# A change to a kernel

A Trainium2 kernel in Tile. Each change is traced through the code before it is run; then its result is given, and at the end why.

## The kernel

This version passes the check below. Parts that the changes do not touch are left out, as marked.

~~~python
from contextlib import ExitStack
import concourse.bass as bass
import concourse.tile as tile
from concourse import mybir
from concourse._compat import with_exitstack
F32 = mybir.dt.float32
AF = mybir.ActivationFunctionType
ALU = mybir.AluOpType
AX = mybir.AxisListType
PSUM = bass.MemoryType.PSUM
DRAM = bass.MemoryType.DRAM
H = W = 56
L = H * W
C = 192
CP = 96
D1 = 576
CH = 448
NCH = L // CH
TT = 112
WS, SHIFT, NH, HD = 7, 3, 6, 32
PT_ = WS * 2 * WS
DI, NS, R = 384, 16, 12
ND = DI // 128
NG = 2
@with_exitstack
def model(ctx: ExitStack, tc: tile.TileContext, a: dict, out: bass.AP, debug=None):
    nc = tc.nc
    B = out.shape[0]
    const = ctx.enter_context(tc.tile_pool(name="const", bufs=1))
    dram = ctx.enter_context(tc.tile_pool(name="dram", bufs=1, space=DRAM))
    def load_const(pool, name, eng=None):
        t = pool.tile(list(a[name].shape), F32, name=name + "_sb")
        (eng or nc.sync).dma_start(out=t, in_=a[name])
        return t
    ident = load_const(const, "ident")
    gmat = load_const(const, "gmat")
    eps5 = const.tile([128, 1], F32, name="eps5")
    nc.vector.memset(eps5, 1e-5)
    stats0 = const.tile([CP, B, 2, 2], F32, name="stats0")
    ext = [dram.tile([D1, TT], F32, name=f"ext{i}") for i in range(2)]
    qv_d = [dram.tile([L, D1], F32, name=f"qv{b}") for b in range(B)]
    o_d = [[dram.tile([L, D1], F32, name=f"o{i}_{b}") for b in range(B)] for i in range(2)]
    x2_d = [dram.tile([C, L], F32, name=f"x2_{b}") for b in range(B)]
    x3_d = [dram.tile([C, L], F32, name=f"x3_{b}") for b in range(B)]
    z_d = [dram.tile([128, ND, L], F32, name=f"z{b}") for b in range(B)]
    xc_d = [dram.tile([128, ND, L], F32, name=f"xc{b}") for b in range(B)]
    dt_d = [dram.tile([128, L], F32, name=f"dt{b}") for b in range(B)]
    bc_d = [dram.tile([128, L], F32, name=f"bc{b}") for b in range(B)]
    def blocks(ap):
        return ap.rearrange("(k p) l -> p k l", p=CP)
    def group_stats(x, sp, ps, mean_out, rstd_out):
        st = sp.tile([CP, 2, NCH, 6], F32, name="gn_st")
        mv = sp.tile([CP, 2, 2], F32, name="gn_mv")
        for k in range(2):
            for j in range(NCH):
                nc.vector.bn_stats(out=st[:, k, j, :], in_=x[:, k, j * CH : (j + 1) * CH])
            nc.vector.bn_aggr(out=mv[:, k, :], in_=st[:, k].rearrange("p j s -> p (j s)"))
        pm = ps.tile([128, 512], F32, name="ps_gn", tag="ps")
        nc.tensor.matmul(pm[:CP, 0:2], gmat, mv[:, :, 0], start=True, stop=True)
        nc.vector.tensor_copy(mean_out, pm[:CP, 0:2])
        dm = sp.tile([CP, 2], F32, name="gn_dm")
# ... lines 62 to 64 left out
        pv = ps.tile([128, 512], F32, name="ps_gn", tag="ps")
        nc.tensor.matmul(pv[:CP, 0:2], gmat, dm, start=True, stop=True)
        sd = sp.tile([CP, 2], F32, name="gn_sd")
        nc.scalar.activation(sd, pv[:CP, 0:2], AF.Sqrt, bias=eps5[:CP])
        nc.vector.reciprocal(rstd_out, sd)
    def normalize(dst, src, mean, rstd):
        nc.vector.tensor_scalar(dst, src, mean, rstd, ALU.subtract, ALU.mult)
    with tc.tile_pool(name="rpe", bufs=2) as rp, tc.tile_pool(name="rpe_ps", bufs=2, space=PSUM) as rps:
        pos = load_const(rp, "pos")
        slope = load_const(rp, "slope")
        nc.vector.tensor_scalar(slope, slope, 0.0, 1.0, ALU.max, ALU.min)
        nc.vector.tensor_scalar(slope, slope, 1.0 - 0.95, 0.95, ALU.mult, ALU.add)
        zeros = rp.tile([CP, W - 1], F32, name="zeros")
        nc.vector.memset(zeros, 0.0)
        decay = rp.tile([CP, 6, TT], F32, name="decay")
        nc.vector.memset(decay, 1.0)
        for c in range(6):
            nc.vector.tensor_tensor_scan(
                decay[:, c, W : 2 * W - 1],
                slope[:, c : c + 1].to_broadcast([CP, W - 1]),
                zeros,
                1.0,
                ALU.mult,
                ALU.add,
            )
            nc.vector.tensor_copy(decay[:, c, 0 : W - 1], decay[:, c, 2 * W - 2 : W - 1 : -1])
        for i in range(2):
            w0, b0 = load_const(rp, f"t{i}_w0"), load_const(rp, f"t{i}_b0")
            ws, bs = load_const(rp, f"t{i}_ws"), load_const(rp, f"t{i}_bs")
            wo, bo = load_const(rp, f"t{i}_wo"), load_const(rp, f"t{i}_bo")
            h = rp.tile([32, TT], F32, name="rpe_h")
            nc.vector.tensor_scalar(h, pos, w0, b0, ALU.mult, ALU.add)
            nc.vector.tensor_scalar_max(h, h, 0.0)
            for j in range(3):
                ph = rps.tile([128, 512], F32, name="ps_rpe")
                nc.tensor.matmul(ph[:32, :TT], ws[:, j, :], h, start=True, stop=True)
                h = rp.tile([32, TT], F32, name="rpe_h")
                nc.vector.tensor_scalar(h, ph[:32, :TT], bs[:, j : j + 1], 0.0, ALU.add, ALU.max)
            ea = rp.tile([CP, 6, TT], F32, name="rpe_ea")
            for c in range(6):
                pa = rps.tile([128, 512], F32, name="ps_rpe")
                nc.tensor.matmul(pa[:CP, :TT], wo[:, c * CP : (c + 1) * CP], h, start=True, stop=True)
                nc.vector.scalar_tensor_tensor(
                    ea[:, c, :], pa[:CP, :TT], bo[:, c : c + 1], decay[:, c, :], ALU.add, ALU.mult
                )
            nc.gpsimd.dma_start(out=blocks(ext[i]), in_=ea)
    with (
        tc.tile_pool(name="qv_w", bufs=1) as wp,
        tc.tile_pool(name="qv", bufs=2) as sp,
        tc.tile_pool(name="qv_ps", bufs=2, space=PSUM) as ps,
        tc.tile_pool(name="qv_ps4", bufs=6, space=PSUM) as ps4,
    ):
        wqv = wp.tile([CP + 1, 2, 2 * D1], F32, name="wqv")
        nc.sync.dma_start(out=wqv[:CP, 0, :], in_=a["wqv"][0:CP])
        nc.sync.dma_start(out=wqv[:, 1, :], in_=a["wqv"][CP : 2 * CP + 1])
        for b in range(B):
            x = sp.tile([CP, 2, L], F32, name="x0")
            nc.sync.dma_start(out=x, in_=blocks(a["x"][b]))
            group_stats(x, sp, ps, stats0[:, b, :, 0], stats0[:, b, :, 1])
            xn = sp.tile([CP + 1, 2, L], F32, name="xn0")
# ... lines 125 to 127 left out
            for g in range(NCH):
                qv = sp.tile([TT, 4, D1], F32, name="qv")
                for t in range(4):
                    tok = slice((4 * g + t) * TT, (4 * g + t + 1) * TT)
                    sl = sp.tile([TT, 2 * D1], F32, name="sl", bufs=3)
                    for n in range(3):
                        pq = ps4.tile([TT, 384], F32, name="ps_qv")
# ... lines 135 to 142 left out
    NB = min(4, B)
    TC = 24
    G = NB * (H // 2)
    with (
        tc.tile_pool(name="tz", bufs=3) as sp,
        tc.tile_pool(name="tz_t", bufs=1) as tp,
        tc.tile_pool(name="tz_ps", bufs=8, space=PSUM) as ps,
    ):
        tm = [tp.tile([TT, TC, TT], F32, name=f"tm{i}") for i in range(3)]
# ... lines 152 to 154 left out
        for b0 in range(0, B, NB):
            for ax in range(2):
                def view(d, half, c0):
                    if ax == 0:
                        v = d.rearrange("(h w u) c -> u h w c", h=H, u=2)
                        return v[half, :, :, c0 : c0 + CP]
                    v = d.rearrange("(h u w) c -> u w h c", u=2, w=W)
                    return v[half, :, :, c0 : c0 + CP]
                for c0 in range(0, D1, CP):
                    x = sp.tile([TT, G, CP], F32, name="tzx")
# ... lines 165 to 170 left out
                    for c1 in range(0, CP, TC):
# ... lines 172 to 179 left out
                        for c2 in range(0, TC, 4):
                            po = ps.tile([TT, 4, G], F32, name="ps_tz")
# ... lines 182 to 197 left out
    with (
        tc.tile_pool(name="l1_w", bufs=1) as wp,
        tc.tile_pool(name="l1", bufs=2) as sp,
        tc.tile_pool(name="l1_ps", bufs=5, space=PSUM) as ps,
        tc.tile_pool(name="l1_pss", bufs=1, space=PSUM) as pss,
    ):
        w_p, p_b = load_const(wp, "w_p"), load_const(wp, "p_b")
        w_o, o_b = load_const(wp, "w_o"), load_const(wp, "o_b")
        w_qkv = wp.tile([CP + 1, 2, 3 * C], F32, name="w_qkv")
# ... lines 207 to 210 left out
        bias = wp.tile([PT_, NH, WS, 2, WS], F32, name="bias")
# ... lines 212 to 220 left out
        bmask = wp.tile([PT_, 4, 6, PT_], F32, name="bmask")
# ... lines 222 to 227 left out
        for b in range(B):
            x = sp.tile([CP, 2, L], F32, name="x1")
            nc.sync.dma_start(out=x, in_=blocks(a["x"][b]))
            xn = sp.tile([CP + 1, 2, L], F32, name="xn1", bufs=1)
            for k in range(2):
                normalize(xn[:CP, k], x[:, k], stats0[:, b, k, 0:1], stats0[:, b, k, 1:2])
            for j in range(NCH):
                tok = slice(j * CH, (j + 1) * CH)
                ot = []
                for i in range(2):
                    o = sp.tile([TT, 4, D1], F32, name=f"ot{i}")
                    nc.sync.dma_start(out=o, in_=o_d[i][b][tok, :].rearrange("(t p) c -> p t c", p=TT))
                    ot.append(o)
                s = sp.tile([CP, 6, CH], F32, name="s", bufs=1)
                for c in range(6):
                    col = slice(c * CP, (c + 1) * CP)
                    pp = ps.tile([128, 512], F32, name="ps1", tag="ps")
# ... lines 245 to 248 left out
                    gate = sp.tile([CP, CH], F32, name="gate")
                    nc.scalar.activation(gate, pp[:CP, :CH], AF.Silu, bias=p_b[:, c : c + 1])
                    pt = ps.tile([128, 512], F32, name="ps1", tag="ps")
# ... lines 252 to 261 left out
                for m in range(2):
                    py = ps.tile([128, 512], F32, name="ps1", tag="ps")
# ... lines 264 to 276 left out
            mr = sp.tile([CP, 2, 2], F32, name="mr1")
            group_stats(x, sp, ps, mr[:, :, 0], mr[:, :, 1])
            xr = sp.tile([CP + 1, 2, 4, H, 2 * WS], F32, name="xn1", bufs=1)
# ... lines 280 to 294 left out
            for wh in range(H // WS):
                rows = slice(wh * WS, (wh + 1) * WS)
                n = WS * W
                qk = sp.tile([CP, 4, 4, PT_], F32, name="qk")
                for m in range(4):
                    pq = ps.tile([128, 512], F32, name="ps1", tag="ps")
# ... lines 301 to 304 left out
                oT = sp.tile([CP, 2, 4, PT_], F32, name="oT")
                for p in range(4):
                    win = [xr[: CP + k, k, p, rows, :].rearrange("p i j -> p (i j)") for k in range(2)]
                    kind = 2 * (wh == 7) + (p == 3)
                    pv = ps.tile([128, 512], F32, name="ps1", tag="ps")
# ... lines 310 to 315 left out
                    v = sp.tile([PT_, C], F32, name="v")
                    nc.scalar.copy(v, pv[:PT_, :C])
                    pS = pss.tile([PT_, 3, 512], F32, name="ps_s")
# ... lines 319 to 328 left out
                    S = sp.tile([PT_, 6, PT_], F32, name="S", bufs=3)
# ... lines 330 to 337 left out
                    mx = sp.tile([PT_, 6], F32, name="mx")
# ... lines 339 to 341 left out
                    sm = sp.tile([PT_, 6], F32, name="sm")
# ... lines 343 to 345 left out
                    ST = sp.tile([PT_, 6, PT_], F32, name="ST")
                    for g in range(2):
                        pt = ps.tile([128, 512], F32, name="ps1", tag="ps")
# ... lines 349 to 355 left out
                    po = ps.tile([128, 512], F32, name="ps1", tag="ps")
# ... lines 357 to 371 left out
                for m in range(2):
                    py = ps.tile([128, 512], F32, name="ps1", tag="ps")
# ... lines 374 to 391 left out
    with (
        tc.tile_pool(name="l2_w", bufs=1) as wp,
        tc.tile_pool(name="l2", bufs=2) as sp,
        tc.tile_pool(name="l2_ps", bufs=8, space=PSUM) as ps,
    ):
        cw2, cb2 = load_const(wp, "cw2"), load_const(wp, "cb2")
        cw3, cb3 = load_const(wp, "cw3"), load_const(wp, "cb3")
        w_in, w_xdt, w_xbc = load_const(wp, "w_in"), load_const(wp, "w_xdt"), load_const(wp, "w_xbc")
        dg2 = wp.tile([CP, 2, 9, CP], F32, name="dg2")
        for k in range(2):
            for t in range(9):
                nc.vector.tensor_scalar_mul(dg2[:, k, t, :], ident[:CP, :CP], cw2[:, k, t : t + 1])
        dg3 = wp.tile([128, ND, 9, 128], F32, name="dg3")
        for d in range(ND):
            for t in range(9):
                nc.vector.tensor_scalar_mul(dg3[:, d, t, :], ident, cw3[:, d, t : t + 1])
        xp2 = wp.tile([CP, 2, H + 2, W + 2], F32, name="xp2")
        xp3 = wp.tile([128, ND, H + 2, W + 2], F32, name="xp3")
        nc.gpsimd.memset(xp2, 0.0)
        nc.gpsimd.memset(xp3, 0.0)
        def conv(psum, diag, src, j):
            for t in range(9):
                dy, dx = divmod(t, 3)
                nc.tensor.matmul(
                    psum, diag[:, t, :], src[:, 8 * j + dy : 8 * j + dy + 8, dx : dx + W], start=t == 0, stop=t == 8
                )
        for b in range(B):
            x = sp.tile([CP, 2, L], F32, name="x2", bufs=1)
            nc.sync.dma_start(out=x, in_=blocks(x2_d[b]))
            mr = sp.tile([CP, 2, 2], F32, name="mr2")
            group_stats(x, sp, ps, mr[:, :, 0], mr[:, :, 1])
            for k in range(2):
                normalize(
# ... lines 425 to 429 left out
            for j in range(NCH):
                tok = slice(j * CH, (j + 1) * CH)
                for k in range(2):
                    py = ps.tile([128, 512], F32, name="ps2", tag="ps")
                    conv(py[:CP, :CH], dg2[:, k], xp2[:, k], j)
                    nc.vector.scalar_tensor_tensor(
                        x[:, k, tok], py[:CP, :CH], cb2[:, k : k + 1], x[:, k, tok], ALU.add, ALU.add
                    )
            nc.gpsimd.dma_start(out=blocks(x3_d[b]), in_=x)
            if debug:
                nc.sync.dma_start(out=blocks(debug["x3"][b]), in_=x)
            mr = sp.tile([CP, 2, 2], F32, name="mr3")
            group_stats(x, sp, ps, mr[:, :, 0], mr[:, :, 1])
            xn = sp.tile([CP, 2, L], F32, name="xn3", bufs=1)
            for k in range(2):
                normalize(xn[:, k], x[:, k], mr[:, k, 0:1], mr[:, k, 1:2])
            for j in range(NCH):
                tok = slice(j * CH, (j + 1) * CH)
                zt = sp.tile([128, ND, CH], F32, name="zt")
                for m in range(2 * ND):
                    pz = ps.tile([128, 512], F32, name="ps2", tag="ps")
                    for k in range(2):
                        nc.tensor.matmul(
                            pz[:, :CH], w_in[:, k, m * 128 : (m + 1) * 128], xn[:, k, tok], start=k == 0, stop=k == 1
                        )
                    if m < ND:
# ... lines 456 to 458 left out
                        )
                    else:
                        nc.scalar.activation(zt[:, m - ND, :], pz[:, :CH], AF.Silu)
                nc.gpsimd.dma_start(out=z_d[b][:, :, tok], in_=zt)
            dtr = sp.tile([128, L], F32, name="dtr", bufs=1)
            bcr = sp.tile([128, L], F32, name="bcr", bufs=1)
            for j in range(NCH):
                tok = slice(j * CH, (j + 1) * CH)
                xc = sp.tile([128, ND, CH], F32, name="xct")
                for d in range(ND):
                    pc = ps.tile([128, 512], F32, name="ps2", tag="ps")
                    conv(pc[:, :CH], dg3[:, d], xp3[:, d], j)
                    nc.scalar.activation(xc[:, d, :], pc[:, :CH], AF.Silu, bias=cb3[:, d : d + 1])
                nc.gpsimd.dma_start(out=xc_d[b][:, :, tok], in_=xc)
                for w, dst in ((w_xdt, dtr), (w_xbc, bcr)):
                    pr = ps.tile([128, 512], F32, name="ps2", tag="ps")
                    for d in range(ND):
                        nc.tensor.matmul(pr[:, :CH], w[:, d, :], xc[:, d, :], start=d == 0, stop=d == ND - 1)
                    nc.vector.tensor_copy(dst[:64, tok], pr[:64, :CH])
                    nc.scalar.copy(
                        dst[64:].rearrange("p (w h) -> p h w", h=H)[:, 8 * j : 8 * j + 8, :],
                        pr[64:128, :CH].rearrange("p (h w) -> p h w", w=W),
                    )
            nc.gpsimd.dma_start(out=dt_d[b], in_=dtr)
            nc.gpsimd.dma_start(out=bc_d[b], in_=bcr)
    with (
        tc.tile_pool(name="l3_w", bufs=1) as wp,
        tc.tile_pool(name="l3", bufs=2) as sp,
        tc.tile_pool(name="l3_bc", bufs=6) as bcp,
        tc.tile_pool(name="l3_a", bufs=2, space=PSUM) as psa,
        tc.tile_pool(name="l3_y", bufs=1, space=PSUM) as psy,
        tc.tile_pool(name="l3_ps", bufs=1, space=PSUM) as ps,
    ):
        w_dt, dt_b = load_const(wp, "w_dt"), load_const(wp, "dt_b")
        negA = load_const(wp, "A_logs")
        nc.scalar.activation(negA, negA, AF.Exp)
        nc.vector.tensor_scalar_mul(negA, negA, -1.0)
        Ds = load_const(wp, "Ds")
        Dsum = wp.tile([128, ND], F32, name="Dsum")
        nc.vector.tensor_reduce(Dsum, Ds, axis=AX.X, op=ALU.add)
        ln_g, ln_b, w_out = load_const(wp, "ln_g"), load_const(wp, "ln_b"), load_const(wp, "w_out")
        ones = wp.tile([128, 128], F32, name="ones")
        nc.vector.memset(ones, 1.0 / DI)
        def scan_view(t, slot, j):
            if slot < 2:
                return t[:, :, j * CH : (j + 1) * CH].rearrange("p d (u v) -> p d u v", v=H)
            return t.rearrange("p d (h w) -> p d w h", w=W)[:, :, 8 * j : 8 * j + 8, :]
        ysum = wp.tile([128, ND, L], F32, name="ysum")
        xcs = {}
        def prepare(b, slot, j):
            if b not in xcs:
                xcs[b] = sp.tile([128, ND, L], F32, name="xc", bufs=1)
                nc.sync.dma_start(out=xcs[b], in_=xc_d[b])
            dtr = sp.tile([128, CH], F32, name="dtc")
            nc.sync.dma_start(out=dtr, in_=dt_d[b][:, j * CH : (j + 1) * CH])
            delta = sp.tile([128, ND, CH], F32, name="delta")
            for d in range(ND):
                pd = ps.tile([128, 512], F32, name="ps3", tag="ps")
                nc.tensor.matmul(pd[:, :CH], w_dt[:, slot, d * 128 : (d + 1) * 128], dtr, start=True, stop=True)
                nc.scalar.activation(delta[:, d, :], pd[:, :CH], AF.Softplus, bias=dt_b[:, slot, d : d + 1])
            du = sp.tile([128, ND, CH], F32, name="du")
            nc.gpsimd.tensor_mul(
                du.rearrange("p d (u v) -> p d u v", v=H),
                delta.rearrange("p d (u v) -> p d u v", v=H),
                scan_view(xcs[b], slot, j),
            )
            return delta, du
        def finish(b, j):
            tok = slice(j * CH, (j + 1) * CH)
            zt = sp.tile([128, ND, CH], F32, name="zt", bufs=1)
            nc.sync.dma_start(out=zt, in_=z_d[b][:, :, tok])
            x3 = sp.tile([CP, 2, CH], F32, name="x3", bufs=1)
            nc.sync.dma_start(out=x3, in_=blocks(x3_d[b])[:, :, tok])
            def mean(src):
                p = ps.tile([128, 512], F32, name="ps3", tag="ps")
                for d in range(ND):
                    nc.tensor.matmul(p[:, :CH], ones, src[:, d, :], start=d == 0, stop=d == ND - 1)
                return p[:, :CH]
            yc = sp.tile([128, ND, CH], F32, name="yc", bufs=1)
            mu = mean(ysum[:, :, tok])
            nc.vector.tensor_sub(yc, ysum[:, :, tok], mu.unsqueeze(1).to_broadcast([128, ND, CH]))
            sq = sp.tile([128, ND, CH], F32, name="e", bufs=1)
            nc.scalar.activation(sq, yc, AF.Square)
            rs = sp.tile([128, CH], F32, name="rs", bufs=1)
            nc.scalar.activation(rs, mean(sq), AF.Ln, bias=eps5)
            nc.scalar.activation(rs, rs, AF.Exp, scale=-0.5)
            nc.gpsimd.tensor_mul(yc, yc, rs.unsqueeze(1).to_broadcast([128, ND, CH]))
            for d in range(ND):
                nc.scalar.activation(
                    yc[:, d, :], yc[:, d, :], AF.Identity, scale=ln_g[:, d : d + 1], bias=ln_b[:, d : d + 1]
                )
            nc.gpsimd.tensor_mul(yc, yc, zt)
            for m in range(2):
                po = ps.tile([128, 512], F32, name="ps3", tag="ps")
                for d in range(ND):
                    nc.tensor.matmul(
                        po[:CP, :CH], w_out[:, d, m * CP : (m + 1) * CP], yc[:, d, :], start=d == 0, stop=d == ND - 1
                    )
                nc.vector.tensor_add(x3[:, m, :], x3[:, m, :], po[:CP, :CH])
            nc.gpsimd.dma_start(out=blocks(out[b])[:, :, tok], in_=x3)
        steps = [
            (b, slot, j)
            for b in range(B)
            for slot in range(4)
            for j in (range(NCH - 1, -1, -1) if slot % 2 else range(NCH))
        ]
        ready = prepare(*steps[0])
        state = None
        NHALF = NS // 2
        for i, (b, slot, j) in enumerate(steps):
            tok = slice(j * CH, (j + 1) * CH)
            step = slice(None, None, -1) if slot % 2 else slice(None)
            last = 0 if slot % 2 else CH - 1
            if i % NCH == 0:
                state = None
            delta, du = ready
            yps = [psy.tile([128, 512], F32, name=f"ps_y{d}") for d in range(ND)]
            new_state = sp.tile([128, ND, NS], F32, name="state")
            for h0 in (0, NHALF):
                bms, cms = [], []
                for n0 in range(h0, h0 + NHALF, NG):
                    for ts, name, r0 in ((bms, "bm", 32 * slot + n0), (cms, "cm", 32 * slot + NS + n0)):
                        t = bcp.tile([128, NG, CH], F32, name=name)
                        nc.sync.dma_start(
                            out=t, in_=bc_d[b][r0 : r0 + NG, tok].unsqueeze(0).to_broadcast([128, NG, CH])
                        )
                        ts.append(t)
                for d in range(ND):
                    for k in range(NHALF // NG):
                        n0 = h0 + NG * k
                        on_pool = (d * (NHALF // NG) + k) * 5 % 12 < 5
                        dA = psa.tile([128, NG, 512], F32, name="ps_a")
                        for n in range(NG):
                            nc.scalar.activation(
                                dA[:, n, :CH], delta[:, d, :], AF.Exp, scale=negA[:, slot, d, n0 + n : n0 + n + 1]
                            )
                        hs = sp.tile([128, NG, CH], F32, name="hs", bufs=4)
                        nc.gpsimd.tensor_mul(hs, du[:, d : d + 1, :].to_broadcast([128, NG, CH]), bms[k])
                        h = hs if on_pool else dA[:, :, :CH]
                        for n in range(NG):
                            nc.vector.tensor_tensor_scan(
                                h[:, n, step],
                                dA[:, n, :CH][:, step],
                                hs[:, n, step],
                                0.0 if state is None else state[:, d, n0 + n : n0 + n + 1],
                                ALU.mult,
                                ALU.add,
                            )
                        hc = sp.tile([128, NG, CH], F32, name="hc", bufs=4)
                        (nc.gpsimd if on_pool else nc.vector).tensor_mul(hc, h, cms[k])
                        nc.scalar.copy(new_state[:, d, n0 : n0 + NG], h[:, :, last])
                        for n in range(NG):
                            nc.tensor.matmul(
                                yps[d][:, :CH],
                                ident,
                                hc[:, n, :],
                                start=n0 + n == 0,
                                stop=n0 + n == NS - 1,
                            )
                if h0 == 0 and i + 1 < len(steps):
                    ready = prepare(*steps[i + 1])
                if h0 == 0 and slot == 0 and b > 0:
                    finish(b - 1, j)
            state = new_state
            for d in range(ND):
                if slot == 0:
                    nc.vector.scalar_tensor_tensor(
                        ysum[:, d, tok], xcs[b][:, d, tok], Dsum[:, d : d + 1], yps[d][:, :CH], ALU.mult, ALU.add
                    )
                else:
                    yv = scan_view(ysum, slot, j)[:, d]
                    nc.vector.tensor_add(yv, yv, yps[d][:, :CH].rearrange("p (u v) -> p u v", v=H))
        for j in range(NCH):
            finish(B - 1, j)
def constants():
    import numpy as np
    f = np.float32
    group = np.arange(CP) // 6
    gmat = np.where(group[:, None] == group[None, :], f(1.0) / f(6.0), f(0.0)).astype(f)
    offs = np.arange(-(W - 1), W, dtype=f)
    pos = np.zeros(TT, f)
    pos[: 2 * W - 1] = np.where(offs >= 0, offs, -(W + offs))
    pos = np.ascontiguousarray(np.broadcast_to(pos, (32, TT)))
    i, j = np.divmod(np.arange(PT_), 2 * WS)
    masks = np.zeros((PT_, 4, PT_), f)
    for last_row in range(2):
        for last_pair in range(2):
            row = np.where(i < WS - SHIFT, 1, 2) * last_row
            col = np.where(j < WS, 0, np.where(j - WS < WS - SHIFT, 1, 2)) * last_pair
            region, window = 3 * row + col, j // WS
            m = np.where(region[:, None] != region[None, :], f(-100.0), f(0.0))
            masks[:, 2 * last_row + last_pair, :] = np.where(window[:, None] != window[None, :], f(-1e30), m)
    return {"ident": np.eye(128, dtype=f), "gmat": gmat, "pos": pos, "masks": masks}
def layouts(i):
    import numpy as np
    def parts(v, p=CP):
        v = np.asarray(v)
        return v.reshape((-1, p) + v.shape[1:]).swapaxes(0, 1)
    def with_bias(w, b):
        return np.concatenate([np.asarray(w).T, np.asarray(b)[None]], axis=0)
    a = {"x": np.asarray(i["x"]).transpose(0, 3, 1, 2).reshape(-1, C, L)}
    p = "L0_conv_"
# ... lines 661 to 665 left out
    a["slope"] = parts(np.asarray(i[p + "slope"])[0])
    for n, t in enumerate(("t1_", "t2_")):
        a[f"t{n}_w0"] = i[p + t + "w0"]
        a[f"t{n}_b0"] = np.asarray(i[p + t + "b0"])[:, None]
        a[f"t{n}_ws"] = np.asarray(i[p + t + "ws"]).transpose(2, 0, 1)
        a[f"t{n}_bs"] = np.asarray(i[p + t + "bs"]).T
# ... lines 672 to 681 left out
    a["w_in"] = parts(np.asarray(i[p + "in_proj_w"]).T)
    a["cw3"] = parts(np.asarray(i[p + "conv_w"]).reshape(DI, 9), 128)
    a["cb3"] = parts(i[p + "conv_b"], 128)
    order = [0, 2, 1, 3]
    xw, dw = np.asarray(i[p + "x_proj_w"]), np.asarray(i[p + "dt_w"])
    w_xdt = np.zeros((DI, 128), np.float32)
    w_xbc = np.zeros((DI, 128), np.float32)
    w_dt = np.zeros((128, 4, DI), np.float32)
    for s, k in enumerate(order):
        w_xdt[:, 32 * s : 32 * s + R] = xw[k, :R].T
        w_xbc[:, 32 * s : 32 * s + 32] = xw[k, R:].T
        w_dt[32 * s : 32 * s + R, s] = dw[k].T
    a["w_xdt"], a["w_xbc"], a["w_dt"] = parts(w_xdt, 128), parts(w_xbc, 128), w_dt
    a["dt_b"] = np.asarray(i[p + "dt_b"])[order].reshape(4, ND, 128).transpose(2, 0, 1)
    a["A_logs"] = np.asarray(i[p + "A_logs"]).reshape(4, ND, 128, NS)[order].transpose(2, 0, 1, 3)
    a["Ds"] = np.asarray(i[p + "Ds"]).reshape(4, ND, 128).transpose(2, 1, 0)
    a["ln_g"], a["ln_b"] = parts(i[p + "ln_g"], 128), parts(i[p + "ln_b"], 128)
    a["w_out"] = parts(np.asarray(i[p + "out_proj_w"]).T, 128)
    a.update(constants())
    return {k: np.ascontiguousarray(v) for k, v in a.items()}
def kernel(**inputs):
    import numpy as np
    import concourse.bacc as bacc
    from concourse.bass_utils import run_bass_kernel_spmd
    arrays = layouts(inputs)
    nc = bacc.Bacc("TRN2", target_bir_lowering=False, num_devices=1)
    aps = {
        k: nc.dram_tensor(f"in_{k}_dram", v.shape, mybir.dt.from_np(v.dtype), kind="ExternalInput").ap()
        for k, v in arrays.items()
    }
    out = nc.dram_tensor("out_dram", arrays["x"].shape, F32, kind="ExternalOutput").ap()
    with tile.TileContext(nc) as tc:
        model(tc, aps, out)
    r = run_bass_kernel_spmd(nc, [{f"in_{k}_dram": v for k, v in arrays.items()}], core_ids=[0])
    y = r.results[0]["out_dram"].reshape(-1, C, H, W)
    return np.ascontiguousarray(y.transpose(0, 2, 3, 1))
~~~

## The check

Each version is built for the chip and then run in the instruction-level simulator with its race detector on. The run must end, and the outputs must be finite and agree with the reference within bounds. A version can fail by a data race, a semaphore race, a deadlock, NaN or inf, wrong values, a read of memory that it has not written, or a refusal by the build. The simulator fills memory that was never written with NaN and refuses most reads of bytes that still belong to an earlier tile. Tile gives a tile its slot at its first write; tiles of one tag take their slots in the order in which the code first writes them, while other ready work may be reordered; a deadlock over slots is found when the kernel is built.

## Change 1, to the kernel above

~~~diff
--- before.py
+++ after.py
@@ -22,6 +22,7 @@
 DI, NS, R = 384, 16, 12
 ND = DI // 128
 NG = 2
+NP = NS // NG
 @with_exitstack
 def model(ctx: ExitStack, tc: tile.TileContext, a: dict, out: bass.AP, debug=None):
     nc = tc.nc
@@ -484,10 +485,10 @@
     with (
         tc.tile_pool(name="l3_w", bufs=1) as wp,
         tc.tile_pool(name="l3", bufs=2) as sp,
-        tc.tile_pool(name="l3_bc", bufs=6) as bcp,
+        tc.tile_pool(name="l3_bc", bufs=NP) as bcp,
         tc.tile_pool(name="l3_a", bufs=2, space=PSUM) as psa,
         tc.tile_pool(name="l3_y", bufs=1, space=PSUM) as psy,
-        tc.tile_pool(name="l3_ps", bufs=1, space=PSUM) as ps,
+        tc.tile_pool(name="l3_ps", bufs=2, space=PSUM) as ps,
     ):
         w_dt, dt_b = load_const(wp, "w_dt"), load_const(wp, "dt_b")
         negA = load_const(wp, "A_logs")
@@ -499,34 +500,68 @@
         ln_g, ln_b, w_out = load_const(wp, "ln_g"), load_const(wp, "ln_b"), load_const(wp, "w_out")
         ones = wp.tile([128, 128], F32, name="ones")
         nc.vector.memset(ones, 1.0 / DI)
+        zero2 = wp.tile([128, NG], F32, name="zero2")
+        nc.vector.memset(zero2, 0.0)
+        fold = wp.tile([128, 64], F32, name="fold")
+        for r in (0, 64):
+            nc.vector.tensor_copy(fold[r : r + 64, :], ident[r : r + 64, r : r + 64])
+        ysum = wp.tile([128, ND, L], F32, name="ysum")
         def scan_view(t, slot, j):
             if slot < 2:
-                return t[:, :, j * CH : (j + 1) * CH].rearrange("p d (u v) -> p d u v", v=H)
-            return t.rearrange("p d (h w) -> p d w h", w=W)[:, :, 8 * j : 8 * j + 8, :]
-        ysum = wp.tile([128, ND, L], F32, name="ysum")
-        xcs = {}
-        def prepare(b, slot, j):
+                return t[:, j * CH : (j + 1) * CH].rearrange("p (u v) -> p u v", v=H)
+            return t.rearrange("p (h w) -> p w h", w=W)[:, 8 * j : 8 * j + 8, :]
+        chunks = [
+            (b, slot, j)
+            for b in range(B)
+            for slot in range(4)
+            for j in (range(NCH - 1, -1, -1) if slot % 2 else range(NCH))
+        ]
+        pairs = [(i, d, k) for i in range(len(chunks)) for d in range(ND) for k in range(NP)]
+        xcs, bms, cms, deltas, dus, dts, states, hss, das, hcs, yps, ysb = ({} for _ in range(12))
+        def load_bc(i, k):
+            b, slot, j = chunks[i]
+            for ts, name, r0 in ((bms, "bm", 32 * slot + NG * k), (cms, "cm", 32 * slot + NS + NG * k)):
+                ts[i, k] = bcp.tile([128, NG, CH], F32, name=name)
+                src = bc_d[b][r0 : r0 + NG, j * CH : (j + 1) * CH]
+                nc.sync.dma_start(out=ts[i, k], in_=src.unsqueeze(0).to_broadcast([128, NG, CH]))
+        def load_chunk(i):
+            b, slot, j = chunks[i]
             if b not in xcs:
                 xcs[b] = sp.tile([128, ND, L], F32, name="xc", bufs=1)
                 nc.sync.dma_start(out=xcs[b], in_=xc_d[b])
-            dtr = sp.tile([128, CH], F32, name="dtc")
-            nc.sync.dma_start(out=dtr, in_=dt_d[b][:, j * CH : (j + 1) * CH])
-            delta = sp.tile([128, ND, CH], F32, name="delta")
+            dts[i] = sp.tile([128, CH], F32, name="dtc")
+            nc.sync.dma_start(out=dts[i], in_=dt_d[b][:, j * CH : (j + 1) * CH])
+        def prepare(i):
+            b, slot, j = chunks[i]
+            delta = deltas[i] = sp.tile([128, ND, CH + 2], F32, name="delta")
+            nc.gpsimd.memset(delta[:, :, 0 : CH + 2 : CH + 1], 1e38)
+            def step(d):
+                pd = ps.tile([128, 512], F32, name="ps3", tag="ps")
+                row = slice(32 * slot, 32 * slot + R)
+                nc.tensor.matmul(
+                    pd[:, :CH], w_dt[row, d * 128 : (d + 1) * 128], dts[i][row, :], start=True, stop=True
+                )
+                return pd
+            def softplus(d, pd):
+                nc.scalar.activation(
+                    delta[:, d, 1 : CH + 1], pd[:, :CH], AF.Softplus, bias=dt_b[:, slot, d : d + 1]
+                )
+            pds = [step(0), step(1)]
+            yield
+            softplus(0, pds[0])
+            pds.append(step(2))
+            softplus(1, pds[1])
+            softplus(2, pds[2])
             for d in range(ND):
-                pd = ps.tile([128, 512], F32, name="ps3", tag="ps")
-                nc.tensor.matmul(pd[:, :CH], w_dt[:, slot, d * 128 : (d + 1) * 128], dtr, start=True, stop=True)
-                nc.scalar.activation(delta[:, d, :], pd[:, :CH], AF.Softplus, bias=dt_b[:, slot, d : d + 1])
-            du = sp.tile([128, ND, CH], F32, name="du")
-            nc.gpsimd.tensor_mul(
-                du.rearrange("p d (u v) -> p d u v", v=H),
-                delta.rearrange("p d (u v) -> p d u v", v=H),
-                scan_view(xcs[b], slot, j),
-            )
-            return delta, du
+                yield
+                du = dus[i, d] = sp.tile([128, 1, CH], F32, name="du", bufs=4)
+                nc.gpsimd.tensor_mul(
+                    du[:, 0, :].rearrange("p (u v) -> p u v", v=H),
+                    delta[:, d, 1 : CH + 1].rearrange("p (u v) -> p u v", v=H),
+                    scan_view(xcs[b][:, d], slot, j),
+                )
         def finish(b, j):
             tok = slice(j * CH, (j + 1) * CH)
-            zt = sp.tile([128, ND, CH], F32, name="zt", bufs=1)
-            nc.sync.dma_start(out=zt, in_=z_d[b][:, :, tok])
             x3 = sp.tile([CP, 2, CH], F32, name="x3", bufs=1)
             nc.sync.dma_start(out=x3, in_=blocks(x3_d[b])[:, :, tok])
             def mean(src):
@@ -536,100 +571,170 @@
                 return p[:, :CH]
             yc = sp.tile([128, ND, CH], F32, name="yc", bufs=1)
             mu = mean(ysum[:, :, tok])
+            yield
             nc.vector.tensor_sub(yc, ysum[:, :, tok], mu.unsqueeze(1).to_broadcast([128, ND, CH]))
-            sq = sp.tile([128, ND, CH], F32, name="e", bufs=1)
+            sq = sp.tile([128, ND, CH], F32, name="sq", tag="sq", bufs=1)
+            yield
             nc.scalar.activation(sq, yc, AF.Square)
             rs = sp.tile([128, CH], F32, name="rs", bufs=1)
-            nc.scalar.activation(rs, mean(sq), AF.Ln, bias=eps5)
+            var = mean(sq)
+            yield
+            nc.scalar.activation(rs, var, AF.Ln, bias=eps5)
             nc.scalar.activation(rs, rs, AF.Exp, scale=-0.5)
+            zt = sp.tile([128, ND, CH], F32, name="zt", tag="sq", bufs=1)
+            nc.sync.dma_start(out=zt, in_=z_d[b][:, :, tok])
+            yield
             nc.gpsimd.tensor_mul(yc, yc, rs.unsqueeze(1).to_broadcast([128, ND, CH]))
+            yield
             for d in range(ND):
                 nc.scalar.activation(
                     yc[:, d, :], yc[:, d, :], AF.Identity, scale=ln_g[:, d : d + 1], bias=ln_b[:, d : d + 1]
                 )
             nc.gpsimd.tensor_mul(yc, yc, zt)
+            yield
             for m in range(2):
                 po = ps.tile([128, 512], F32, name="ps3", tag="ps")
                 for d in range(ND):
                     nc.tensor.matmul(
                         po[:CP, :CH], w_out[:, d, m * CP : (m + 1) * CP], yc[:, d, :], start=d == 0, stop=d == ND - 1
                     )
+                yield
                 nc.vector.tensor_add(x3[:, m, :], x3[:, m, :], po[:CP, :CH])
-            nc.gpsimd.dma_start(out=blocks(out[b])[:, :, tok], in_=x3)
-        steps = [
-            (b, slot, j)
-            for b in range(B)
-            for slot in range(4)
-            for j in (range(NCH - 1, -1, -1) if slot % 2 else range(NCH))
-        ]
-        ready = prepare(*steps[0])
-        state = None
-        NHALF = NS // 2
-        for i, (b, slot, j) in enumerate(steps):
-            tok = slice(j * CH, (j + 1) * CH)
-            step = slice(None, None, -1) if slot % 2 else slice(None)
-            last = 0 if slot % 2 else CH - 1
-            if i % NCH == 0:
-                state = None
-            delta, du = ready
-            yps = [psy.tile([128, 512], F32, name=f"ps_y{d}") for d in range(ND)]
-            new_state = sp.tile([128, ND, NS], F32, name="state")
-            for h0 in (0, NHALF):
-                bms, cms = [], []
-                for n0 in range(h0, h0 + NHALF, NG):
-                    for ts, name, r0 in ((bms, "bm", 32 * slot + n0), (cms, "cm", 32 * slot + NS + n0)):
-                        t = bcp.tile([128, NG, CH], F32, name=name)
-                        nc.sync.dma_start(
-                            out=t, in_=bc_d[b][r0 : r0 + NG, tok].unsqueeze(0).to_broadcast([128, NG, CH])
-                        )
-                        ts.append(t)
-                for d in range(ND):
-                    for k in range(NHALF // NG):
-                        n0 = h0 + NG * k
-                        on_pool = (d * (NHALF // NG) + k) * 5 % 12 < 5
-                        dA = psa.tile([128, NG, 512], F32, name="ps_a")
-                        for n in range(NG):
-                            nc.scalar.activation(
-                                dA[:, n, :CH], delta[:, d, :], AF.Exp, scale=negA[:, slot, d, n0 + n : n0 + n + 1]
-                            )
-                        hs = sp.tile([128, NG, CH], F32, name="hs", bufs=4)
-                        nc.gpsimd.tensor_mul(hs, du[:, d : d + 1, :].to_broadcast([128, NG, CH]), bms[k])
-                        h = hs if on_pool else dA[:, :, :CH]
-                        for n in range(NG):
-                            nc.vector.tensor_tensor_scan(
-                                h[:, n, step],
-                                dA[:, n, :CH][:, step],
-                                hs[:, n, step],
-                                0.0 if state is None else state[:, d, n0 + n : n0 + n + 1],
-                                ALU.mult,
-                                ALU.add,
-                            )
-                        hc = sp.tile([128, NG, CH], F32, name="hc", bufs=4)
-                        (nc.gpsimd if on_pool else nc.vector).tensor_mul(hc, h, cms[k])
-                        nc.scalar.copy(new_state[:, d, n0 : n0 + NG], h[:, :, last])
-                        for n in range(NG):
-                            nc.tensor.matmul(
-                                yps[d][:, :CH],
-                                ident,
-                                hc[:, n, :],
-                                start=n0 + n == 0,
-                                stop=n0 + n == NS - 1,
-                            )
-                if h0 == 0 and i + 1 < len(steps):
-                    ready = prepare(*steps[i + 1])
-                if h0 == 0 and slot == 0 and b > 0:
-                    finish(b - 1, j)
-            state = new_state
-            for d in range(ND):
-                if slot == 0:
-                    nc.vector.scalar_tensor_tensor(
-                        ysum[:, d, tok], xcs[b][:, d, tok], Dsum[:, d : d + 1], yps[d][:, :CH], ALU.mult, ALU.add
-                    )
-                else:
-                    yv = scan_view(ysum, slot, j)[:, d]
-                    nc.vector.tensor_add(yv, yv, yps[d][:, :CH].rearrange("p (u v) -> p u v", v=H))
-        for j in range(NCH):
-            finish(B - 1, j)
+            nc.sync.dma_start(out=blocks(out[b])[:, :, tok], in_=x3)
+        def tokens(i):
+            return (slice(0, CH), CH, 0) if chunks[i][1] % 2 else (slice(1, CH + 1), 0, CH)
+        def on_pool(d, k):
+            return (d * NP + k) * 5 % 12 < 5
+        def inject(g):
+            i, d, k = pairs[g]
+            hs = hss[g] = sp.tile([128, NG, CH + 1], F32, name="hs", bufs=5)
+            nc.gpsimd.tensor_mul(
+                hs[:, :, tokens(i)[0]], dus[i, d].to_broadcast([128, NG, CH]), bms[i, k]
+            )
+        def initial(g):
+            i, d, k = pairs[g]
+            src = zero2 if i % NCH == 0 else states[i - 1][:, d, NG * k : NG * k + NG]
+            nc.scalar.copy(hss[g][:, :, tokens(i)[1]], src)
+        def decay(g):
+            i, d, k = pairs[g]
+            slot = chunks[i][1]
+            dA = psa.tile([128, 1024], F32, name="ps_a")
+            dA = das[g] = dA[:, : NG * (CH + 1)].rearrange("p (n t) -> p n t", n=NG)
+            at = slot % 2
+            for n in range(NG):
+                c = NG * k + n
+                nc.scalar.activation(
+                    dA[:, n, :], deltas[i][:, d, at : at + CH + 1], AF.Exp, scale=negA[:, slot, d, c : c + 1]
+                )
+        def scan(g):
+            i, d, k = pairs[g]
+            step = slice(None, None, -1) if chunks[i][1] % 2 else slice(None)
+            dA, hs = (t.rearrange("p n t -> p (n t)")[:, step] for t in (das[g], hss[g]))
+            h = hs if on_pool(d, k) else dA
+            nc.vector.tensor_tensor_scan(h, dA, hs, 0.0, ALU.mult, ALU.add)
+        def times_c(g, eng):
+            i, d, k = pairs[g]
+            h = hss[g] if on_pool(d, k) else das[g]
+            hc = hcs[g] = sp.tile([128, NG, CH], F32, name="hc", tag="hc", bufs=4)
+            eng.tensor_mul(hc, h[:, :, tokens(i)[0]], cms[i, k])
+        def keep_state(g):
+            i, d, k = pairs[g]
+            if i not in states:
+                states[i] = sp.tile([128, ND, NS], F32, name="state")
+            h = hss[g] if on_pool(d, k) else das[g]
+            nc.scalar.copy(states[i][:, d, NG * k : NG * k + NG], h[:, :, tokens(i)[2]])
+        def add_up(g):
+            i, d, k = pairs[g]
+            if k == 0:
+                yps[i, d] = psy.tile([128, 2, 512], F32, name="ps_y")
+            for r in range(2):
+                row = slice(64 * r, 64 * r + 64)
+                for n in range(NG):
+                    nc.tensor.matmul(
+                        yps[i, d][64 * n : 64 * n + 64, r, :CH],
+                        ident[row, row],
+                        hcs[g][row, n, :],
+                        start=k == 0,
+                        stop=k == NP - 1,
+                    )
+        def take_sum(i, d):
+            ysb[i, d] = sp.tile([128, 2, CH], F32, name="ysb", tag="hc", bufs=4)
+            nc.scalar.copy(ysb[i, d], yps[i, d][:, :, :CH])
+        def fold_sum(i, d):
+            pf = yps[i, d] = ps.tile([128, 512], F32, name="ps3", tag="ps")
+            for r in range(2):
+                nc.tensor.matmul(pf[64 * r : 64 * r + 64, :CH], fold, ysb[i, d][:, r, :], start=True, stop=True)
+        def add_sum(i, d):
+            b, slot, j = chunks[i]
+            tok, p = slice(j * CH, (j + 1) * CH), yps[i, d][:, :CH]
+            if slot == 0:
+                nc.vector.scalar_tensor_tensor(
+                    ysum[:, d, tok], xcs[b][:, d, tok], Dsum[:, d : d + 1], p, ALU.mult, ALU.add
+                )
+            else:
+                yv = scan_view(ysum[:, d], slot, j)
+                nc.vector.tensor_add(yv, yv, p.rearrange("p (u v) -> p u v", v=H))
+        def drain(stages):
+            for _ in stages:
+                pass
+        with tc.manual_schedule():
+            load_chunk(0)
+            for k in range(NP):
+                load_bc(0, k)
+            drain(prepare(0))
+            ahead, last = 3, len(pairs) - 1
+            for g in range(ahead):
+                inject(g)
+            initial(0), initial(1)
+            decay(0)
+            stages = iter(())
+            work = iter(())
+            for g, (i, d, k) in enumerate(pairs):
+                b, slot, j = chunks[i]
+                if d == 0 and k == 0:
+                    if slot == 0 and b > 0:
+                        work = finish(b - 1, j)
+                    if i + 1 < len(chunks):
+                        load_chunk(i + 1)
+                if d == 1 and k == 0 and i + 1 < len(chunks):
+                    stages = prepare(i + 1)
+                pi, pd, pk = pairs[g - 1]
+                if g + ahead <= last:
+                    inject(g + ahead)
+                if g and on_pool(pd, pk):
+                    times_c(g - 1, nc.gpsimd)
+                if g:
+                    keep_state(g - 1)
+                if g < last:
+                    decay(g + 1)
+                if g + 2 <= last:
+                    initial(g + 2)
+                scan(g)
+                if not on_pool(d, k):
+                    times_c(g, nc.vector)
+                if g and pd == ND - 1 and pi + 1 < len(chunks):
+                    load_bc(pi + 1, pk)
+                if g >= 2:
+                    add_up(g - 2)
+                done = (i, d - 1) if d else (i - 1, ND - 1)
+                if done[0] >= 0:
+                    if k == 2:
+                        take_sum(*done)
+                    if k == 3:
+                        fold_sum(*done)
+                    if k == 4:
+                        add_sum(*done)
+                next(stages, None)
+                next(work, None)
+            if on_pool(d, k):
+                times_c(last, nc.gpsimd)
+            for g in (last - 1, last):
+                add_up(g)
+            take_sum(i, d)
+            fold_sum(i, d)
+            add_sum(i, d)
+            for j in range(NCH):
+                drain(finish(B - 1, j))
 def constants():
     import numpy as np
     f = np.float32
@@ -686,11 +791,11 @@
     xw, dw = np.asarray(i[p + "x_proj_w"]), np.asarray(i[p + "dt_w"])
     w_xdt = np.zeros((DI, 128), np.float32)
     w_xbc = np.zeros((DI, 128), np.float32)
-    w_dt = np.zeros((128, 4, DI), np.float32)
+    w_dt = np.zeros((128, DI), np.float32)
     for s, k in enumerate(order):
         w_xdt[:, 32 * s : 32 * s + R] = xw[k, :R].T
         w_xbc[:, 32 * s : 32 * s + 32] = xw[k, R:].T
-        w_dt[32 * s : 32 * s + R, s] = dw[k].T
+        w_dt[32 * s : 32 * s + R] = dw[k].T
     a["w_xdt"], a["w_xbc"], a["w_dt"] = parts(w_xdt, 128), parts(w_xbc, 128), w_dt
     a["dt_b"] = np.asarray(i[p + "dt_b"])[order].reshape(4, ND, 128).transpose(2, 0, 1)
     a["A_logs"] = np.asarray(i[p + "A_logs"]).reshape(4, ND, 128, NS)[order].transpose(2, 0, 1, 3)
~~~

### Trace

1. Hunks in order.
- `NP = NS // NG` = 8.
- Pools: `l3_bc` goes from 6 to 8 bufs and `l3_ps` from 1 to 2. `l3_y` stays at 1, but its tile becomes `[128, 2, 512]`.
- New constants `zero2` and `fold`; `ysum` moves up; `scan_view` loses its d axis.
- `load_bc`, `load_chunk` and a generator `prepare` appear. `delta` widens to CH+2 with 1e38 at both ends, and `du` is split per d with bufs=4.
- `finish` becomes a generator, with `sq` and `zt` under one tag.
- The main loop becomes a software pipeline over `pairs` inside `tc.manual_schedule()`: `hs` bufs=5, `hc`/`ysb` bufs=4, 64-row matmuls plus a fold.
- The host `w_dt` becomes `[128, DI]`.

2. PSUM space. `ps_a` is 1024 fp32 = 2 banks, times 2 = 4. `ps_y` takes 2 banks and `ps` takes 2. The total is 8 of 8.

3. SBUF bytes per partition.
- `ysum` 37632, `xc` 37632, bm+cm 2·8·3584 = 57344: 132608.
- `hs` 5·3616 = 18080, `hc` 14336, `delta` 2·5408 = 10816, `du` 7168: 183008.
- `dtc` 3584, `x3` 3584, `sq` 5376, `yc` 5376, `rs` 1792, `state` 384: 203104.
- Weights: 1536+64+768+64+32+32+32+2304+512+32+256 = 5632: 208736.
- `const`: 512+384+32 plus 16·B, about 1 KiB: about 209.8 thousand, against about 208 KiB. It fits.

4. Joined scan. Forward: `delta[0:449]` has 1e38 at index 0, and negA·1e38 is hugely negative or -inf, so Exp gives 0. `hs` holds the initial value at column 0, so the state there is 0·previous + initial, and row n=1 restarts the same way. Reverse: `at`=1, the marker falls at dA column 448, the initial value at column 448, data in 0..447 and the kept state at column 0. The memset slice `0:450:449` names exactly 0 and 449. All 449 columns of both operands are written. `dA` is the one PSUM input and `hs` is SBUF, so the operands are legal.

5. `w_dt` rows. `slice(32*slot, 32*slot+12)` starts at 0, 32, 64 or 96 for both operands. The host writes `w_dt[32*s : 32*s+R]` for the same rows, and the removed zero rows contributed nothing.

6. `add_up`. Could row tiles meet in one bank? Row half r writes bank r, and n picks partitions 64n..64n+63. The Trainium skill's PSUM page clears bits per bank and written quadrant, so each `start` touches only its own quarter. Different row tiles stay in different banks. The fold sums partitions q and 64+q of bank r into partition 64r+q, which is the sum over n. `fold` is copied from the two diagonal blocks of `ident`. The arithmetic is right.

7. `ps_y` has one slot. At k=2 the code runs `add_up(g - 2)`, the first write of the new tile, before `take_sum(*done)`, the last read of the old one. Is this a deadlock? The PE waits for the ACT copy. That copy needs the k=7 matmuls, issued at k=1, and a slot of tag `hc`. With `hc(g)` already written, `ysb` takes the slot of `hc(g-3)`, freed by `add_up(g-3)` one trip before. When g is a pool pair it takes that of `hc(g-4)`. ACT work ahead of the copy needs `scan(g-1)`, `das(g-1)` and `inject(g+2)`, none behind the stalled matmul. No cycle exists per engine. It would be one only if `manual_schedule` placed instructions in a single global order, which the page does not show.

8. `ps` slots. At position 8 of a slot-0 chunk, `step(0)` and `step(1)` precede the `tensor_add` that reads the second `po`. `step(1)` waits on DVE, whose add needs only earlier PE work. Same shape as step 7, no cycle.

9. Other slots, positions 0..23 in a chunk.
- `hs(g+3)` reuses `hs(g-2)`, whose readers were issued at g-1.
- `dus[i+1,2]` at position 12 reuses `dus[i,1]`, whose last reader, `inject` for position 15, opens that same trip.
- `load_bc(i+1,k)` at position 17+k follows `inject` (13+k) and `times_c` (at most 17+k, earlier in the trip). Its first reader is at 21+k.
- `dus[i+1,0]` exists at position 10 and is needed at 21.
- `xcs[b+1]` is first written in chunk 27, after `prepare(27)` ended in chunk 26, and slot-0 `add_sum` ended long before.
- `states` has two live tiles at most.

10. Does `finish` still read a complete `ysum`? Formerly all `ysum` additions of a chunk ran at its end, before the next chunk's `finish`. Now chunk i's d=2 sum is added at `k == 4` of chunk i+1, through `done = (i - 1, ND - 1)`.
- Chunk 27 is (b=0, slot 3, j=0), because slot 3 counts j down.
- Chunk 28 is (1, 0, 0). At position 0 it sets `work = finish(0, 0)`, and the closing `next(work, None)` issues `mean(ysum[:, :, tok])`. Position 1 issues the `tensor_sub` from `ysum`.
- `add_sum(27, 2)` is issued at position 4. Its view is `[:, 0:8, :]` of "p w h": all h, w 0..7. Inside tok 0 (h 0..7) that is 64 tokens.
So the mean and `yc` for these tokens use `ysum[:, 2]` without the fourth direction. Tile orders the later add after these reads, so this is no race, and the memory was written before, so no NaN.

11. How far does it reach? `finish(0, 1)` runs in chunk 29, after the add, so tokens with h≥8 are right. `finish(B-1, j)` runs after the final `add_sum`, so the last image is right. Every earlier image has 64 tokens where 128 of 384 channels lack one of four scan sums. LayerNorm and `w_out` spread this over all 192 output channels of those tokens. `b > 0` must occur, so B≥2 is needed. B is not printed, though `min(4, B)` and the batch loops suggest more than one image. The bounds are not printed either.

12. Tail. `if on_pool(d, k)` at (2,7): 23·5 % 12 = 7, so vector, already issued. The last two `add_up`, `take_sum`, `fold_sum` and `add_sum` follow in order. `sq` and `zt` share one slot: `zt` waits for the `mean(sq)` matmuls, issued earlier.

13. Weighing. The slot inversions of steps 7 and 8 resolve per engine. The stale read of `ysum` at each image boundary is certain on every schedule when B≥2, and gives finite, wrong numbers in a small patch. What remains open is B and whether the bounds tolerate the patch. The forecast is wrong values.

Verdict before the run: it gives wrong values (chance of passing: 27 in 100).

### Result

The version produced NaN or inf.

~~~text
NonfiniteError: dt.float32@delta_33047_set:[[1350, 128], [1, 449]]_scaled_and_biased has 128 nonfinite elements, 0.22271714922048996%
~~~

## Trying a fix

The message names a `delta` view of 128 partitions by 449 columns, after scale and bias, with 128 nonfinite elements. 128 of 128·449 is 0.2227%: one column, the marker. `nc.gpsimd.memset(..., 1e38)` set this off: `decay` scales it by `negA`, and any `negA` below about -3.4 passes the fp32 limit of 3.4e38. Step 4 foresaw -inf, but the check refuses it before Exp. The marker must stay finite after scaling yet drive Exp to 0; 1e30 does both, and one memset feeds both scan directions. A second printed fault, steps 10 and 11, is mended too: `finish(0, 0)` reads `ysum` at position 0, before `add_sum(27, 2)` at position 4. Starting it at position 4, whose `next(work, None)` follows `add_sum`, supplies the order.

~~~diff
--- before.py
+++ after.py
@@ -535,5 +535,5 @@
             b, slot, j = chunks[i]
             delta = deltas[i] = sp.tile([128, ND, CH + 2], F32, name="delta")
-            nc.gpsimd.memset(delta[:, :, 0 : CH + 2 : CH + 1], 1e38)
+            nc.gpsimd.memset(delta[:, :, 0 : CH + 2 : CH + 1], 1e30)
             def step(d):
                 pd = ps.tile([128, 512], F32, name="ps3", tag="ps")
@@ -692,9 +692,8 @@
             for g, (i, d, k) in enumerate(pairs):
                 b, slot, j = chunks[i]
-                if d == 0 and k == 0:
-                    if slot == 0 and b > 0:
-                        work = finish(b - 1, j)
-                    if i + 1 < len(chunks):
-                        load_chunk(i + 1)
+                if d == 0 and k == 4 and slot == 0 and b > 0:
+                    work = finish(b - 1, j)
+                if d == 0 and k == 0 and i + 1 < len(chunks):
+                    load_chunk(i + 1)
                 if d == 1 and k == 0 and i + 1 < len(chunks):
                     stages = prepare(i + 1)
~~~

1e30 stays finite for `negA` down to -3.4e8, and Exp of the product is 0 for any plausible `negA`. The moved `finish` spans positions 4 to 12 and reads `ysum` at 4 and 5, before the slot-0 overwrite at 12. Its `ps` tiles now interleave with `prepare`, yet each slot's former reader is issued before reuse, so the known inversion there goes. No space is added. A fault hidden behind the NaN check remains the risk. Chance of passing: 86 in 100.

The patched version passed the check.

The run confirms that the marker no longer overflows; the patched version was not run on a chip. For this marker the new value only satisfies the checker: Exp of the scaled marker is 0 with the old value and with the new one. The need of the moved `finish` under this check is unproven: with B = 1 it never acts in the loop. It closes the order of steps 10 and 11 for B≥2, giving up the start at positions 0 to 3. Four leading `yield` lines in `finish` would serve too.

## Why change 1 failed

The rule comes from the message: the checker demands finite values for the scaled and biased input of an activation, before the function is applied. Before the change `delta`, the input of these activations, held only Softplus results, and each row's scan was a separate instruction with its own initial value.

On a chip the old value is harmless at this place: the Trainium skill's page "ScalarE: Activation LUTs" gives -Inf→0 for exp, measured, so the decay factor would be the intended 0. Only the checker objects.

The trace in hindsight. Step 4 stopped short. Its arithmetic holds, but it wrote that "negA·1e38 is hugely negative or -inf, so Exp gives 0" and closed on the result of Exp. The assumption was that an infinite intermediate is acceptable; whether the check's "NaN or inf" also covers a value on the way to the function was not asked. The printed lines sufficed to raise the question: `negA` is minus the exponential of `A_logs` over 16 states, and `1e38` leaves it little room.

Steps 10 and 11 follow the order correctly. The patched version changes that order together with the marker, so its pass does not tell whether the stale read would have failed the check; B and the bounds are not printed. Step 13 went wrong in its forecast: it named only B and the bounds as open and left out the marker, which is what stopped the run. A non-finite value met during the run would come before any comparison of outputs.

To carry over. When a large constant serves as a marker that an activation's scale multiplies, bound constant times the largest scale, plus any bias, against the fp32 maximum, because this checker tests the scaled and biased input and not only the function's result.
